# Kept attention in layer 1: GpSimd builds the below-threshold scores from the scores and thresholds themselves, with new signalling from the search and a smaller comparison buffer

A Trainium2 kernel in raw Bass, reviewed for correctness before it was run.

## The reference

~~~python
import numpy as np
import jax
import jax.numpy as jnp
def _softmax(x, axis=-1):
    return jax.nn.softmax(x, axis=axis)
def _gelu(x):
    return jax.nn.gelu(x, approximate=True)
def _silu(x):
    return jax.nn.silu(x)
def _sigmoid(x):
    return jax.nn.sigmoid(x)
def _layernorm(x, axis=-1, eps=1e-05):
    m = jnp.mean(x, axis=axis, keepdims=True)
    v = jnp.var(x, axis=axis, keepdims=True)
    return (x - m) / jnp.sqrt(v + eps)
def _scatter_add(tgt, idx, src, axis=0):
    return tgt.at[idx].add(src)
def _segment_sum(src, seg, n):
    return jax.ops.segment_sum(src, seg, n)
kernel_name = 'mk_lm_tower_d2_tok_ids4096_r4_b8214f'
def setup_inputs(seed: int=0):
    np.random.seed(seed)
    _w = jnp.asarray
    def _rec_inputs():
        import jax
        import jax.numpy as jnp
        _rk = jax.random.key(seed)
        x = jax.random.randint(jax.random.fold_in(_rk, 1), (2, 1024), 0, 12564, jnp.int32)
        return x
    x = _rec_inputs()
    def _L0_tok_setup():
        import jax, jax.numpy as jnp
        import numpy as np
        VOCAB = 50257
        C = 8
        B, T = (4, 1024)
        key = jax.random.key(seed)
        k1, k2, k3 = jax.random.split(key, 3)
        token_ids = jax.random.randint(k1, (B, T), 0, VOCAB)
        dim_embedding = jax.random.normal(k2, (VOCAB, C), dtype=jnp.float32)
        compatibility = jax.random.normal(k3, (C, C), dtype=jnp.float32) * 0.1
        return {'token_ids': token_ids, 'dim_embedding': dim_embedding, 'compatibility': compatibility}
    _L0_tok_all = _L0_tok_setup()
    _L0_tok_in = {k: v for k, v in _L0_tok_all.items() if k in ('dim_embedding', 'compatibility')}
    del _L0_tok_all
    def _L0_attn_setup():
        import jax, jax.numpy as jnp
        import numpy as np
        DIM = 1024
        NUM_HEAD = 32
        NUM_KV_HEAD = 8
        ROPE_THETA = 10000.0
        B, T = (2, 512)
        def apply_rope(x, start_pos=0, theta=ROPE_THETA):
            d = x.shape[-1]
            half = d // 2
            inv_freq = 1.0 / theta ** (jnp.arange(0, half, dtype=jnp.float32) / half)
            pos = jnp.arange(x.shape[1], dtype=jnp.float32) + start_pos
            ang = pos[:, None] * inv_freq[None, :]
            cos = jnp.cos(ang)[None, :, None, :]
            sin = jnp.sin(ang)[None, :, None, :]
            x1, x2 = (x[..., :half], x[..., half:])
            return jnp.concatenate([x1 * cos - x2 * sin, x1 * sin + x2 * cos], axis=-1)
        key = jax.random.key(seed)
        ks = jax.random.split(key, 5)
        scale = 0.02
        X = jax.random.normal(ks[0], (B, T, DIM), dtype=jnp.float32)
        Wq = jax.random.normal(ks[1], (DIM, DIM), dtype=jnp.float32) * scale
        Wk = jax.random.normal(ks[2], (DIM, DIM // NUM_HEAD * NUM_KV_HEAD), dtype=jnp.float32) * scale
        Wv = jax.random.normal(ks[3], (DIM, DIM // NUM_HEAD * NUM_KV_HEAD), dtype=jnp.float32) * scale
        Wo = jax.random.normal(ks[4], (DIM, DIM), dtype=jnp.float32) * scale
        return {'X': X, 'Wq': Wq, 'Wk': Wk, 'Wv': Wv, 'Wo': Wo}
    _L0_attn_all = _L0_attn_setup()
    _L0_attn_in = {k: v for k, v in _L0_attn_all.items() if k in ('Wq', 'Wk', 'Wv', 'Wo')}
    del _L0_attn_all
    def _L0_ffn_setup():
        import jax, jax.numpy as jnp
        import numpy as np
        R = 16
        NUM_EXPERTS = 8
        TOP_K = 2
        LORA_ALPHA = 32
        SCALING = LORA_ALPHA / R
        key = jax.random.key(seed)
        ks = jax.random.split(key, 6)
        d_in, d_out = (1024, 1024)
        x = jax.random.normal(ks[0], (4, 512, d_in), dtype=jnp.float32)
        W_base = jax.random.normal(ks[1], (d_out, d_in), dtype=jnp.float32) * 0.02
        b_base = jax.random.normal(ks[2], (d_out,), dtype=jnp.float32) * 0.02
        W_router = jax.random.normal(ks[3], (NUM_EXPERTS, d_in), dtype=jnp.float32) * 0.01
        A = jax.random.normal(ks[4], (NUM_EXPERTS, R, d_in), dtype=jnp.float32) * 0.02
        B = jax.random.normal(ks[5], (NUM_EXPERTS, d_out, R), dtype=jnp.float32) * 0.02
        return {'x': x, 'W_base': W_base, 'b_base': b_base, 'W_router': W_router, 'A': A, 'B': B}
    _L0_ffn_all = _L0_ffn_setup()
    _L0_ffn_in = {k: v for k, v in _L0_ffn_all.items() if k in ('W_base', 'b_base', 'W_router', 'A', 'B')}
    del _L0_ffn_all
    def _L1_attn_setup():
        import jax, jax.numpy as jnp
        import numpy as np
        H = 32
        HKV = 8
        D = 1024
        HD = D // H
        S = 256
        MASK_OUT = 0.9
        MIN_REMAIN = 128
        THETA = 10000.0
        def rope_tables(seq_len, hd):
            inv_freq = 1.0 / THETA ** (jnp.arange(0, hd, 2, dtype=jnp.float32) / hd)
            t = jnp.arange(seq_len, dtype=jnp.float32)
            freqs = jnp.outer(t, inv_freq)
            emb = jnp.concatenate([freqs, freqs], axis=-1)
            return (jnp.cos(emb), jnp.sin(emb))
        def rotate_half(x):
            x1, x2 = jnp.split(x, 2, axis=-1)
            return jnp.concatenate([-x2, x1], axis=-1)
        def apply_rope(x, cos, sin):
            return x * cos + rotate_half(x) * sin
        key = jax.random.key(seed)
        k0, k1, k2, k3, k4 = jax.random.split(key, 5)
        hidden_states = jax.random.normal(k0, (1, S, D), jnp.float32)
        Wq = jax.random.normal(k1, (D, D), jnp.float32) * 0.02
        Wk = jax.random.normal(k2, (HKV * HD, D), jnp.float32) * 0.02
        Wv = jax.random.normal(k3, (HKV * HD, D), jnp.float32) * 0.02
        Wo = jax.random.normal(k4, (D, D), jnp.float32) * 0.02
        return {'hidden_states': hidden_states, 'Wq': Wq, 'Wk': Wk, 'Wv': Wv, 'Wo': Wo}
    _L1_attn_all = _L1_attn_setup()
    _L1_attn_in = {k: v for k, v in _L1_attn_all.items() if k in ('Wq', 'Wk', 'Wv', 'Wo')}
    del _L1_attn_all
    def _L1_ffn_setup():
        import jax, jax.numpy as jnp
        import numpy as np
        ALPHA = 32
        R = 16
        SCALING = ALPHA / R
        key = jax.random.key(seed)
        k1, k2, k3, k4 = jax.random.split(key, 4)
        B_, S, D = (4, 512, 1024)
        H, r, O = (8, R, 1024)
        x = jax.random.normal(k1, (B_, S, D), dtype=jnp.float32)
        A = jax.random.normal(k2, (H, r, D), dtype=jnp.float32) * 0.02
        Bm = jax.random.normal(k3, (H, O, r), dtype=jnp.float32) * 0.02
        Wr = jax.random.normal(k4, (H, D), dtype=jnp.float32) * 0.02
        br = jnp.zeros((H,), dtype=jnp.float32)
        return {'x': x, 'A': A, 'B': Bm, 'Wr': Wr, 'br': br}
    _L1_ffn_all = _L1_ffn_setup()
    _L1_ffn_in = {k: v for k, v in _L1_ffn_all.items() if k in ('A', 'B', 'Wr', 'br')}
    del _L1_ffn_all
    return {'x': x, 'L0_tok_dim_embedding': _L0_tok_in['dim_embedding'], 'L0_tok_compatibility': _L0_tok_in['compatibility'], 'L0_attn_Wq': _L0_attn_in['Wq'], 'L0_attn_Wk': _L0_attn_in['Wk'], 'L0_attn_Wv': _L0_attn_in['Wv'], 'L0_attn_Wo': _L0_attn_in['Wo'], 'L0_ffn_W_base': _L0_ffn_in['W_base'], 'L0_ffn_b_base': _L0_ffn_in['b_base'], 'L0_ffn_W_router': _L0_ffn_in['W_router'], 'L0_ffn_A': _L0_ffn_in['A'], 'L0_ffn_B': _L0_ffn_in['B'], 'L1_attn_Wq': _L1_attn_in['Wq'], 'L1_attn_Wk': _L1_attn_in['Wk'], 'L1_attn_Wv': _L1_attn_in['Wv'], 'L1_attn_Wo': _L1_attn_in['Wo'], 'L1_ffn_A': _L1_ffn_in['A'], 'L1_ffn_B': _L1_ffn_in['B'], 'L1_ffn_Wr': _L1_ffn_in['Wr'], 'L1_ffn_br': _L1_ffn_in['br']}
def reference(x, L0_tok_dim_embedding, L0_tok_compatibility, L0_attn_Wq, L0_attn_Wk, L0_attn_Wv, L0_attn_Wo, L0_ffn_W_base, L0_ffn_b_base, L0_ffn_W_router, L0_ffn_A, L0_ffn_B, L1_attn_Wq, L1_attn_Wk, L1_attn_Wv, L1_attn_Wo, L1_ffn_A, L1_ffn_B, L1_ffn_Wr, L1_ffn_br):
    import jax
    import jax.numpy as jnp
    def _L0_tok_ref(token_ids, dim_embedding, compatibility):
        import jax, jax.numpy as jnp
        import numpy as np
        VOCAB = 50257
        C = 8
        B, T = (4, 1024)
        dim_probs = jax.nn.softmax(dim_embedding[token_ids], axis=-1)
        compat = jnp.einsum('btc,cd,bsd->bts', dim_probs, compatibility, dim_probs)
        mask_bias = jax.nn.sigmoid(compat) * 2 - 1
        return mask_bias
    def _L0_attn_ref(X, Wq, Wk, Wv, Wo):
        import jax, jax.numpy as jnp
        import numpy as np
        DIM = 1024
        NUM_HEAD = 32
        NUM_KV_HEAD = 8
        ROPE_THETA = 10000.0
        B, T = (2, 512)
        def apply_rope(x, start_pos=0, theta=ROPE_THETA):
            d = x.shape[-1]
            half = d // 2
            inv_freq = 1.0 / theta ** (jnp.arange(0, half, dtype=jnp.float32) / half)
            pos = jnp.arange(x.shape[1], dtype=jnp.float32) + start_pos
            ang = pos[:, None] * inv_freq[None, :]
            cos = jnp.cos(ang)[None, :, None, :]
            sin = jnp.sin(ang)[None, :, None, :]
            x1, x2 = (x[..., :half], x[..., half:])
            return jnp.concatenate([x1 * cos - x2 * sin, x1 * sin + x2 * cos], axis=-1)
        Bs, Ts, C = X.shape
        H, Hkv = (NUM_HEAD, NUM_KV_HEAD)
        dh = C // H
        G = H // Hkv
        Q = apply_rope((X @ Wq).reshape(Bs, Ts, H, dh))
        K = apply_rope((X @ Wk).reshape(Bs, Ts, Hkv, dh))
        V = (X @ Wv).reshape(Bs, Ts, Hkv, dh)
        Qh = Q.transpose(0, 2, 1, 3).reshape(Bs, Hkv, G, Ts, dh)
        Kh = K.transpose(0, 2, 1, 3)
        Vh = V.transpose(0, 2, 1, 3)
        scores = jnp.einsum('bkgtd,bksd->bkgts', Qh, Kh) / jnp.sqrt(jnp.float32(dh))
        causal = jnp.tril(jnp.ones((Ts, Ts), dtype=bool))
        scores = jnp.where(causal[None, None, None], scores, -jnp.inf)
        attn = jax.nn.softmax(scores, axis=-1)
        out = jnp.einsum('bkgts,bksd->bkgtd', attn, Vh)
        out = out.reshape(Bs, H, Ts, dh).transpose(0, 2, 1, 3).reshape(Bs, Ts, C)
        return out @ Wo
    def _L0_ffn_ref(x, W_base, b_base, W_router, A, B):
        import jax, jax.numpy as jnp
        import numpy as np
        R = 16
        NUM_EXPERTS = 8
        TOP_K = 2
        LORA_ALPHA = 32
        SCALING = LORA_ALPHA / R
        orig_shape = x.shape
        d_in = x.shape[-1]
        x_flat = x.reshape(-1, d_in)
        logits = x_flat @ W_router.T
        probs = jax.nn.softmax(logits, axis=-1)
        topk_probs, topk_idx = jax.lax.top_k(probs, TOP_K)
        topk_probs = topk_probs / jnp.sum(topk_probs, axis=-1, keepdims=True)
        onehot = jax.nn.one_hot(topk_idx, NUM_EXPERTS, dtype=x.dtype)
        combine = jnp.einsum('nk,nke->ne', topk_probs, onehot)
        h = jnp.einsum('nd,erd->ner', x_flat, A)
        hw = h * combine[:, :, None]
        expert_out = jnp.einsum('ner,eor->no', hw, B) * SCALING
        base_out = x_flat @ W_base.T + b_base
        out = base_out + expert_out
        return out.reshape(*orig_shape[:-1], W_base.shape[0])
    def _L1_attn_ref(hidden_states, Wq, Wk, Wv, Wo):
        import jax, jax.numpy as jnp
        import numpy as np
        H = 32
        HKV = 8
        D = 1024
        HD = D // H
        S = 256
        MASK_OUT = 0.9
        MIN_REMAIN = 128
        THETA = 10000.0
        def rope_tables(seq_len, hd):
            inv_freq = 1.0 / THETA ** (jnp.arange(0, hd, 2, dtype=jnp.float32) / hd)
            t = jnp.arange(seq_len, dtype=jnp.float32)
            freqs = jnp.outer(t, inv_freq)
            emb = jnp.concatenate([freqs, freqs], axis=-1)
            return (jnp.cos(emb), jnp.sin(emb))
        def rotate_half(x):
            x1, x2 = jnp.split(x, 2, axis=-1)
            return jnp.concatenate([-x2, x1], axis=-1)
        def apply_rope(x, cos, sin):
            return x * cos + rotate_half(x) * sin
        B, Sq, Dm = hidden_states.shape
        dtype = hidden_states.dtype
        neg = jnp.finfo(dtype).min
        q = (hidden_states @ Wq.T).reshape(B, Sq, H, HD).transpose(0, 2, 1, 3)
        k = (hidden_states @ Wk.T).reshape(B, Sq, HKV, HD).transpose(0, 2, 1, 3)
        v = (hidden_states @ Wv.T).reshape(B, Sq, HKV, HD).transpose(0, 2, 1, 3)
        rep = H // HKV
        k = jnp.repeat(k, rep, axis=1)
        v = jnp.repeat(v, rep, axis=1)
        cos, sin = rope_tables(Sq, HD)
        qr = apply_rope(q, cos, sin)
        kr = apply_rope(k, cos, sin)
        draft = jnp.einsum('bhqd,bhkd->bhqk', qr, kr)
        qi = jnp.arange(Sq)
        ki = jnp.arange(Sq)
        causal_future = qi[:, None] < ki[None, :]
        draft = draft + jnp.where(causal_future, neg, jnp.asarray(0.0, dtype))
        num_remain = max(min(Sq, MIN_REMAIN), Sq - int(Sq * MASK_OUT))
        _, draft_indices = jax.lax.top_k(draft, num_remain)
        mask = jnp.full((B, H, Sq, Sq), neg, dtype)
        b_idx = jnp.arange(B)[:, None, None, None]
        h_idx = jnp.arange(H)[None, :, None, None]
        s_idx = jnp.arange(Sq)[None, None, :, None]
        mask = mask.at[b_idx, h_idx, s_idx, draft_indices].set(0.0)
        mask = jnp.where(causal_future[None, None, :, :], neg, mask)
        scores = jnp.einsum('bhqd,bhkd->bhqk', qr, kr) / np.sqrt(HD).astype(np.float32) + mask
        attn = jax.nn.softmax(scores, axis=-1)
        out = jnp.einsum('bhqk,bhkd->bhqd', attn, v)
        out = out.transpose(0, 2, 1, 3).reshape(B, Sq, Dm)
        return out @ Wo.T
    def _L1_ffn_ref(x, A, B, Wr, br):
        import jax, jax.numpy as jnp
        import numpy as np
        ALPHA = 32
        R = 16
        SCALING = ALPHA / R
        H = A.shape[0]
        router_logits = jnp.einsum('bsd,hd->bsh', x, Wr) + br
        scores = H * jax.nn.softmax(router_logits, axis=-1)
        low = jnp.einsum('bsd,hrd->bshr', x, A)
        out = jnp.einsum('bshr,hor,bsh->bso', low, B, scores)
        return SCALING * out
    h = _L0_tok_ref(x, L0_tok_dim_embedding, L0_tok_compatibility)
    h = h + _L0_attn_ref(_layernorm(h, axis=-1), L0_attn_Wq, L0_attn_Wk, L0_attn_Wv, L0_attn_Wo)
    h = h + _L0_ffn_ref(_layernorm(h, axis=-1), L0_ffn_W_base, L0_ffn_b_base, L0_ffn_W_router, L0_ffn_A, L0_ffn_B)
    h = h + _L1_attn_ref(_layernorm(h, axis=-1), L1_attn_Wq, L1_attn_Wk, L1_attn_Wv, L1_attn_Wo)
    h = h + _L1_ffn_ref(_layernorm(h, axis=-1), L1_ffn_A, L1_ffn_B, L1_ffn_Wr, L1_ffn_br)
    return h
_drawn_inputs = setup_inputs
def setup_inputs(seed=0):
    import zlib
    import numpy as np
    out = dict(_drawn_inputs(seed))
    spreads = {'L1_ffn_br': (0.0, 0.278)}
    factors = {'L1_attn_Wq': 4.054, 'L1_attn_Wk': 4.584}
    for name, (base, spread) in spreads.items():
        noise = np.random.default_rng([zlib.crc32(name.encode()), seed]).standard_normal(out[name].shape)
        drawn = base * np.exp(spread * noise) if base else spread * noise
        out[name] = jnp.asarray(drawn.astype(out[name].dtype))
    for name, factor in factors.items():
        out[name] = (out[name] * factor).astype(out[name].dtype)
    return out
~~~

## The kernel before

This version passed the check below.

Parts that the change does not touch are left out, as marked.

~~~python
from contextlib import ExitStack
from itertools import count
import concourse.bass as bass
from concourse import mybir
ALU = mybir.AluOpType
ACT = mybir.ActivationFunctionType
AX_X = mybir.AxisListType.X
F32 = mybir.dt.float32
BF16 = mybir.dt.bfloat16
I32 = mybir.dt.int32
U32 = mybir.dt.uint32
ds = bass.ds
P = 128
B = 2
T = 1024
D = 1024
NT = B * T // P
TT = T // P
KD = D // P
H = 32
HKV = 8
G = H // HKV
DH = D // H
HALF = DH // 2
QK = (H + HKV) * DH
QKV = QK + HKV * DH
NQK = QK // P
SPLITS = 3
Q_PARTS = ((0, 0, 0, 1), (1, 2, 1, 2))
K_PARTS = ((0, 1, 2, 0), (1, 0, 2, 1))
BANK = 512
C = 8
NE = 8
R = 16
ER = NE * R
SCALE = float(DH) ** -0.5
EPS = 1e-5
LORA = 2.0
KEEP = 128
AIM = KEEP - 3.5
MASKED = -1e30
TAKEN = -3e38
SEG = TT * (TT + 1) // 2 * P
NS = 2 * (TT - 1)
PASSES = 5
# ... lines 46 to 79 left out
def token_map(nc, ids, embedding, compat, const, h_dram):
    with ExitStack() as ctx:
        sb = lambda n, s, d=F32: ctx.enter_context(nc.sbuf_tensor(n, s, d))
        ps = lambda n, s: ctx.enter_context(nc.psum_tensor(n, s, F32))
        sem = lambda n: ctx.enter_context(nc.semaphore(n))
# ... lines 85 to 100 left out
        with nc.Block() as block:
            @block.gpsimd
            def _(pool):
                pool.dma_start(idx[:, :], ids).then_inc(ids_in, 16)
                pool.wait_ge(ids_in, 16)
                for j in range(NT):
                    nc.gpsimd.indirect_dma_start(
# ... lines 108 to 172 left out
NUMBERS = count()
# ... lines 174 to 181 left out
def project(nc, tag, w_in, use, w_dram, const, h_dram, qk_dram, v_dram):
    with ExitStack() as ctx:
        sb = lambda n, s, d=F32: ctx.enter_context(nc.sbuf_tensor(tag + n, s, d))
        ps = lambda n, s: ctx.enter_context(nc.psum_tensor(tag + n, s, F32))
        sem = lambda n: ctx.enter_context(nc.semaphore(tag + n))
# ... lines 187 to 201 left out
        ps_qk = ctx.enter_context(nc.psum_tensor(tag + "ps_qk", [P, 3, 2 * BANK], BF16))
# ... lines 203 to 208 left out
        TURNS = chunks(SPLITS * QK, 2 * BANK)
        NQ = len(TURNS)
# ... lines 211 to 213 left out
        with nc.Block() as block:
# ... lines 215 to 299 left out
            def _(act):
# ... lines 301 to 329 left out
                qk_evac(NT - 1, (NT - 1) % 2)
            @block.gpsimd
            def _(pool):
                def step(j, par, first, last):
                    x = rot[:, par, :]
                    hi, mid, lo = (part[:, par, k * QK:(k + 1) * QK] for k in range(SPLITS))
                    if not (isinstance(j, int) and j < 2):
                        pool.wait_ge(qkT_done, j * NQ - NQ)
                    wait_alone(pool, rope_done, j * 3 + 3, const_in, 32)
                    nc.gpsimd.tensor_copy(hi, x)
                    pool.drain()
                    nc.gpsimd.tensor_tensor(x, x, hi, ALU.subtract)
                    pool.drain()
                    nc.gpsimd.tensor_copy(mid, x)
                    pool.drain()
                    nc.gpsimd.tensor_tensor(lo, x, mid, ALU.subtract).then_inc(parts_ready, 1)
                step(0, 0, True, False)
                step(1, 1, False, False)
                with pool.Fori(0, (NT - 4) // 2) as r:
                    for c in (2, 3):
                        step(r * 2 + c, c % 2, False, False)
# ... lines 351 to 353 left out
            def _(dve):
                def norm(j, par):
                    if isinstance(j, int):
                        dve.wait_ge(h_in[par], 16 * (j // 2 + 1))
                    else:
                        dve.wait_ge(h_in[par], (j - par) * 8 + 16)
                    if not (isinstance(j, int) and j < 2):
# ... lines 361 to 363 left out
                def rotate(j, par, n):
                    heads = (BANK if n < 2 else QK - 2 * BANK) // DH
                    a, e = n * BANK, n * BANK + heads * DH
                    dve.wait_ge(qkv_done, j * 3 + n + 1)
# ... lines 368 to 372 left out
                    pos = (j % TT) * (2 * DH)
                    def table(at, size):
                        return rope[:, ds(pos + at, size)].unsqueeze(1).to_broadcast([P, heads, size])
                    nc.vector.tensor_tensor(y, x, table(0, DH), ALU.mult)
                    nc.vector.tensor_tensor(z[:, :, 0:HALF], x[:, :, HALF:DH], table(DH, HALF), ALU.mult)
                    nc.vector.tensor_tensor(z[:, :, HALF:DH], x[:, :, 0:HALF], table(DH + HALF, HALF), ALU.mult)
                    dve.drain()
                    nc.vector.tensor_tensor(rot[:, par, a:e], rot[:, par, a:e], half[:, n, 0:e - a],
                                            ALU.add).then_inc(rope_done, 1)
                def step(j, par, first, last):
                    if not last:
# ... lines 384 to 398 left out
                step(NT - 1, (NT - 1) % 2, False, True)
def load_queries_keys(sp, gi, q, k, qk_dram, arrived, wait=None):
    g, b = gi % HKV, gi // HKV
    q_at, k_at, t_at = g * P, g * DH + H * DH, b * T
    if wait is not None:
        wait()
    for x in range(2):
        for r in range(4):
# ... lines 407 to 409 left out
            sp.dma_start(k[rows, x, :], qk_dram[ds(k_at + K_PARTS[x][r] * QK, DH), ds(t_at, T)]).then_inc(arrived, 16)
def load_values(sp, gi, v, v_dram, arrived, wait=None):
    g, b = gi % HKV, gi // HKV
    v_at = g * (NT * DH) + b * (TT * DH)
    if wait is not None:
        wait()
    sp.dma_start(v, v_dram[:, ds(v_at, TT * DH)]).then_inc(arrived, 16)
# ... lines 417 to 421 left out
def attention(nc, const, qk_dram, v_dram, o_dram):
    GROUPS = B * HKV
    STEPS = 2 * G * TT
    CHUNKS = [c for i in range(TT) for c in [(i, a) for a, _ in chunks((i + 1) * P)]]
    NC = len(CHUNKS)
    with ExitStack() as ctx:
        sb = lambda n, s, d=F32: ctx.enter_context(nc.sbuf_tensor("a0_" + n, s, d))
        ps = lambda n, s: ctx.enter_context(nc.psum_tensor("a0_" + n, s, F32))
        sem = lambda n: ctx.enter_context(nc.semaphore("a0_" + n))
# ... lines 431 to 444 left out
        LOADED = 16 * 17
# ... lines 446 to 454 left out
        PLAN = list(steps())
        IC = 2 * G * NC
        with nc.Block() as block:
# ... lines 458 to 478 left out
            def _(pe):
                pe.wait_ge(const_ready, 1)
                with pe.Fori(0, GROUPS // 2) as it:
# ... lines 482 to 494 left out
                    def evacuated(n):
                        if n % 2 == 0:
                            pe.wait_ge(probT_act, it * (IC // 2) + (n // 2 + 1))
                        else:
                            pe.wait_ge(probT_dve, it * (IC // 2) + (n // 2 + 1))
                    def turn(s, unit, i, mine):
# ... lines 501 to 528 left out
            def _(act):
                with act.Fori(0, GROUPS // 2) as it:
                    def exps(s, unit, i, mine):
# ... lines 532 to 535 left out
                        nc.scalar.activation(prob[:, s % 2, 0:w], ps_s[:, s % 2, 0:w], ACT.Exp, scale=SCALE,
                                             bias=shift[:, s % 16:s % 16 + 1],
                                             accum_out=total[:, unit % 2, i:i + 1]).then_inc(exp_done, 1)
                    def evac(s, unit, i, mine):
                        for n, a, w in mine:
# ... lines 541 to 549 left out
            def _(dve):
# ... lines 551 to 553 left out
                with dve.Fori(0, GROUPS // 2) as it:
                    def maxima(s, unit, i, mine):
# ... lines 556 to 558 left out
                        dve.drain()
                        nc.vector.tensor_scalar(shift[:, c:c + 1], top[:, c:c + 1], -SCALE, None,
                                                ALU.mult).then_inc(shift_ready, 1)
                    def evac(s, unit, i, mine):
# ... lines 563 to 576 left out
                    maxima(*PLAN[0])
                    for s in range(STEPS):
                        if s + 1 < STEPS:
                            maxima(*PLAN[s + 1])
                        evac(*PLAN[s])
                        if s % TT == 2 and s > TT:
                            normalise(s // TT - 1)
                    normalise(2 * G - 1)
def kept_attention(nc, const, qk_dram, v_dram, o_dram):
    PAIRS = B * H // 2
    PPG = G // 2
    TILES = [(m, i) for m in range(2) for i in range(TT)]
    RANKED = [(m, i) for m, i in TILES if i]
    CH = [(n, m, i, a, w) for n, (m, i, a, w) in enumerate(
        (m, i, a, w) for m, i in TILES for a, w in chunks((i + 1) * P))]
    NC = len(CH)
    with ExitStack() as ctx:
        sb = lambda n, s, d=F32: ctx.enter_context(nc.sbuf_tensor("a1_" + n, s, d))
        ps = lambda n, s: ctx.enter_context(nc.psum_tensor("a1_" + n, s, F32))
        sem = lambda n: ctx.enter_context(nc.semaphore("a1_" + n))
        ident, bias_f = sb("ident", [P, P]), sb("bias_f", [P, P])
        ident_b, bias_b = sb("ident_b", [P, P], BF16), sb("bias_b", [P, P], BF16)
        table = sb("table", [P, 5, NS])
        iota = sb("iota", [P, 8])
        q, k, v = sb("q", [P, 2, G, T], BF16), sb("k", [P, 2, T], BF16), sb("v", [P, TT * DH])
        x = sb("x", [P, 2, 2 * SEG])
        prob = sb("prob", [P, 2, 2 * SEG])
        probT = sb("probT", [P, 2, T])
        o = sb("o", [P, TT, G * DH])
        sign = sb("sign", [P, SEG], BF16)
        above = sb("above", [P, 3, T], BF16)
        below = sb("below", [P, 2, T])
        top, shift = sb("top", [P, 2, 2 * TT]), sb("shift", [P, 2, 2 * TT])
        total, inv = sb("total", [P, 2, 2 * TT]), sb("inv", [P, 2 * TT])
        stats, mv = sb("stats", [P, NS, 6]), sb("mv", [P, NS, 2])
        var, var_h, tmp, rs, dev = (sb(n, [P, NS]) for n in ("var", "var_h", "tmp", "rs", "dev"))
        state = sb("state", [P, 2, 4, NS])
        bracket = sb("bracket", [P, 2, 2, 2, NS])
        side = sb("side", [P, 2, NS], I32)
        span, new, open_ = sb("span", [P, 2, NS]), sb("new", [P, NS]), sb("open", [P, NS], I32)
        miss, miss2 = sb("miss", [P, NS]), sb("miss2", [P, NS])
        exact = sb("exact", [P, NS])
        rank, nine = sb("rank", [P, NS]), sb("nine", [P, NS, 9])
        hot, pick = sb("hot", [P, NS, 8]), sb("pick", [P, NS, 8])
        limit, follow = sb("limit", [P, NS]), sb("follow", [P, NS])
        fail, failT = sb("fail", [P, 32]), sb("failT", [P, 32])
        fail2, fail2T, flag, any_flag = sb("fail2", [P, 32]), sb("fail2T", [P, 32]), sb("flag", [P, 32], I32), sb("any", [P, 1], I32)
        quadrants = sb("quadrants", [1, 4], I32)
        best, floor = sb("best", [P, 8]), sb("floor", [P, 1])
        ps_s, ps_t, ps_o = ps("ps_s", [P, 2, 2 * BANK]), ps("ps_t", [P, 3, BANK]), ps("ps_o", [P, 2 * TT, DH])
        const_in, const_ready = sem("const_in"), sem("const_ready")
        qk_in, v_in, o_out = sem("qk_in"), sem("v_in"), sem("o_out")
        s_done, x_ready = sem("s_done"), sem("x_ready")
        t_ready, signs_done = sem("t_ready"), sem("signs_done")
        exp_done, prob_ready = sem("exp_done"), sem("prob_ready")
        above_ready, below_ready, nine_ready = sem("above_ready"), sem("below_ready"), sem("nine_ready")
        turn_done, probT_ready, pv_done, o_ready = sem("turn_done"), sem("probT_ready"), sem("pv_done"), sem("o_ready")
        def ps_seg(m, i):
            return m * SEG + off(i)
        def stages(s):
            return dict(score=s + 1 < PAIRS, search=0 <= s < PAIRS, keep=0 <= s - 1 < PAIRS, value=0 <= s - 2 < PAIRS)
        ALL = dict(score=True, search=True, keep=True, value=True)
        FIRST_LOOP, LOOPS = 4, (PAIRS - 6) // 2
        RANK_ORDER = [*range(0, TT - 2), TT - 1, TT - 2, *range(TT + 1, NS), TT]
        def over_slots(eng, slot):
            for s in range(-1, FIRST_LOOP):
                slot(s, s % 2, stages(s))
            with eng.Fori(0, LOOPS) as r:
                for c in (0, 1):
                    slot(r * 2 + (FIRST_LOOP + c), c, ALL)
            for s in range(FIRST_LOOP + 2 * LOOPS, PAIRS + 2):
                slot(s, s % 2, stages(s))
        def share(seq, part, parts):
            return seq[len(seq) * part // parts:len(seq) * (part + 1) // parts]
        with nc.Block() as block:
            @block.sync
            def _(sp):
                sp.dma_start(ident[:, :], const["ident"]).then_inc(const_in, 16)
                sp.dma_start(bias_f[:, :], const["causal"]).then_inc(const_in, 16)
                sp.dma_start(table[:, :, :], const["search"].rearrange("p (a n) -> p a n", a=5)).then_inc(const_in, 16)
                sp.dma_start(iota[:, :], const["iota"][:, 0:8]).then_inc(const_in, 16)
                load_queries_keys(sp, 0, q[:, :, :, :], k[:, :, :], qk_dram, qk_in)
                load_values(sp, 0, v[:, :], v_dram, v_in)
                def load_next(g):
                    load_queries_keys(sp, g + 1, q[:, :, :, :], k[:, :, :], qk_dram, qk_in,
                                      lambda: wait_alone(sp, s_done, g * (4 * TT) + 4 * TT, const_in, 64))
# ... lines 663 to 676 left out
            def _(pe):
                pe.wait_ge(const_ready, 1)
                def slot(s, par, st):
# ... lines 680 to 693 left out
                    def turn(n, m, i, a, w):
                        if not (isinstance(s, int) and s == 2 and n < 3):
                            pe.wait_ge(probT_ready, (s - 2) * NC + (n - 2))
                        for c in range(0, w, P):
                            at = ps_seg(m, i) + a + c
                            mm = nc.tensor.transpose(ps_t[:, n % 3, c:c + P], prob[:, par, at:at + P], ident[:, :])
                        mm.then_inc(turn_done, 1)
                    def values(n):
# ... lines 702 to 726 left out
            def _(act):
                def slot(s, par, st):
# ... lines 729 to 732 left out
                    EVAC_PASSES = 2
# ... lines 734 to 741 left out
                    def count(p):
# ... lines 743 to 745 left out
                        for n, (m, i) in enumerate(RANKED):
                            at, w = ps_seg(m, i), (i + 1) * P
                            if n == TT - 1:
                                act.drain()
                            ins = nc.scalar.activation(sign[:, off(i):off(i) + w], x[:, par, at:at + w], ACT.Sign, scale=-1.0,
                                                       bias=state[:, par, 0, n:n + 1], accum_out=state[:, par, 2, n:n + 1])
                            if n < NS - 1:
                                evacs(p * NS + n)
                        ins.then_inc(signs_done, 1)
                        evacs(p * NS + NS - 1)
                    def exps(n, y):
                        m, i = TILES[n]
                        at, w = ps_seg(m, i), (i + 1) * P
                        if i:
                            ins = nc.scalar.activation(prob[:, y, at:at + w], x[:, y, at:at + w], ACT.Exp, scale=SCALE,
                                                       bias=shift[:, y, n:n + 1])
                        else:
                            ins = nc.scalar.activation(prob[:, y, at:at + w], x[:, y, at:at + w], ACT.Exp, scale=SCALE,
                                                       bias=shift[:, y, n:n + 1], accum_out=total[:, y, n:n + 1])
                        ins.then_inc(exp_done, 1)
                    EXPS = {2: range(0, TT + 3), 3: range(TT + 3, 2 * TT)}
                    for p in range(PASSES):
                        if st["search"]:
                            count(p)
                        else:
                            for n in range(NS):
                                evacs(p * NS + n)
                        if st["search"] and p in EXPS:
                            if p == 2 and not (isinstance(s, int) and s < 2):
                                act.wait_ge(o_ready, s - 1)
                            for n in EXPS[p]:
                                exps(n, par)
                over_slots(act, slot)
            @block.gpsimd
            def _(pool):
                def slot(s, par, st):
                    y = 1 - par
                    def mask_above(c):
                        n = RANK_ORDER[c]
                        m, i = RANKED[n]
                        at, w = ps_seg(m, i), (i + 1) * P
                        out = below[:, c % 2, 0:w]
                        wait_alone(pool, above_ready, (s - 1) * NS + (c + 1), const_in, 64)
                        if not (isinstance(s, int) and s == 1 and c < 2):
                            wait_alone(pool, nine_ready, (s - 1) * NS + (c - 1), const_in, 64)
                        nc.gpsimd.tensor_scalar(out, above[:, c % 3, 0:w], MASKED, 0.0, ALU.mult, ALU.add)
                        pool.drain()
                        nc.gpsimd.tensor_tensor(out, out, x[:, y, at:at + w], ALU.add).then_inc(below_ready, 1)
                    if st["keep"]:
                        for c in range(NS):
                            mask_above(c)
                over_slots(pool, slot)
            @block.vector
            def _(dve):
                dve.wait_ge(const_in, 64)
                nc.vector.tensor_copy(ident_b[:, :], ident[:, :])
                nc.vector.tensor_copy(bias_b[:, :], bias_f[:, :]).then_inc(const_ready, 1)
                nc.vector.memset(fail[:, :], 0.0)
                nc.vector.memset(fail2[:, :], 0.0)
                nc.vector.memset(floor[:, :], MASKED)
                dve.drain()
                quantile, per_sign, aim, sign_low, sign_high = (table[:, k_, :] for k_ in range(5))
                for z in range(2):
                    for c in (1, 3):
                        nc.vector.tensor_copy(state[:, z, c, :], aim)
                def slot(s, par, st):
                    y = 1 - par
                    t, signs = state[:, par, 0, :], state[:, par, 2, :]
                    def start(z):
                        t0 = state[:, z, 0, :]
                        dve.drain()
                        for n, (m, i) in enumerate(RANKED):
                            at = ps_seg(m, i)
                            step = 1 if i == 1 else 2 if i < 4 else 4
                            nc.vector.bn_stats(stats[:, n, :], x[:, z, at:at + i * P:step])
                        nc.vector.tensor_scalar(shift[:, z, :], top[:, z, :], -SCALE, None, ALU.mult)
                        dve.drain()
                        for n in range(NS):
                            nc.vector.bn_aggr(mv[:, n, :], stats[:, n, :])
                        dve.drain()
                        nc.vector.tensor_scalar(var[:, :], mv[:, :, 1], 1e-20, None, ALU.add)
                        nc.vector.tensor_scalar(var_h[:, :], mv[:, :, 1], 1e-20, -0.5, ALU.add, ALU.mult)
                        dve.drain()
                        inv_sqrt(nc, dve, var[:, :], var_h[:, :], tmp[:, :], rs[:, :], 1)
# ... lines 830 to 832 left out
                        nc.vector.scalar_tensor_tensor(out=bracket[:, z, 0, 0, :], in0=dev[:, :], scalar=-2.5,
                                                       in1=mv[:, :, 0], op0=ALU.mult, op1=ALU.add)
                        nc.vector.tensor_copy(bracket[:, z, 0, 1, :], sign_low)
                        for m in range(2):
# ... lines 837 to 839 left out
                        dve.drain()
                        nc.vector.tensor_tensor(tmp[:, :], tmp[:, :], mv[:, :, 0], ALU.add)
                        nc.vector.tensor_tensor(dev[:, :], dev[:, :], per_sign, ALU.mult)
                        dve.drain()
                        nc.vector.tensor_tensor(t0, tmp[:, :], bracket[:, z, 1, 0, :], ALU.min).then_inc(t_ready, 1)
                    def narrow(p):
                        low, span_t, span_s = bracket[:, par, 0, :, :], span[:, 0, :], span[:, 1, :]
                        dve.wait_ge(signs_done, s * PASSES + (p + 1))
                        nc.vector.tensor_tensor(side[:, :, :], state[:, par, 2:4, :], state[:, par, 1:3, :], ALU.is_lt)
                        nc.vector.tensor_tensor(miss[:, :], signs, aim, ALU.subtract)
                        dve.drain()
                        nc.vector.copy_predicated(bracket[:, par, :, 0, :], side[:, :, :],
                                                  t.unsqueeze(1).to_broadcast([P, 2, NS]))
                        nc.vector.copy_predicated(bracket[:, par, :, 1, :], side[:, :, :],
                                                  signs.unsqueeze(1).to_broadcast([P, 2, NS]))
                        nc.vector.tensor_tensor(miss2[:, :], miss[:, :], miss[:, :], ALU.mult)
                        if p == 0:
                            nc.vector.tensor_tensor(new[:, :], miss[:, :], dev[:, :], ALU.mult)
                            dve.drain()
                            nc.vector.tensor_scalar(open_[:, :], miss2[:, :], 7.2 ** 2, None, ALU.is_gt)
                            nc.vector.tensor_tensor(new[:, :], new[:, :], t, ALU.add)
                            dve.drain()
                            nc.vector.tensor_tensor(new[:, :], new[:, :], bracket[:, par, 1, 0, :], ALU.min)
                            dve.drain()
                            nc.vector.tensor_tensor(new[:, :], new[:, :], low[:, 0, :], ALU.max)
                        else:
                            dve.drain()
                            nc.vector.tensor_tensor(span[:, :, :], low, bracket[:, par, 1, :, :], ALU.subtract)
                            nc.vector.tensor_tensor(new[:, :], low[:, 1, :], aim, ALU.subtract)
                            nc.vector.tensor_scalar(open_[:, :], miss2[:, :], 7.2 ** 2, None, ALU.is_gt)
                            dve.drain()
                            nc.vector.reciprocal(rs[:, :], span_s)
                            nc.vector.tensor_tensor(new[:, :], new[:, :], span_t, ALU.mult)
                            dve.drain()
                            nc.vector.tensor_tensor(new[:, :], new[:, :], rs[:, :], ALU.mult)
                            dve.drain()
                            nc.vector.tensor_tensor(new[:, :], low[:, 0, :], new[:, :], ALU.subtract)
                        dve.drain()
                        ins = nc.vector.copy_predicated(t, open_[:, :], new[:, :])
                        if p < PASSES - 1:
                            ins.then_inc(t_ready, 1)
                    def count_above(c):
                        n = RANK_ORDER[c]
                        m, i = RANKED[n]
                        at, w = ps_seg(m, i), (i + 1) * P
                        nc.vector.tensor_scalar(above[:, c % 3, 0:w], x[:, y, at:at + w], state[:, y, 0, n:n + 1], None,
                                                ALU.is_ge, ALU.add,
                                                accum_out=exact[:, n:n + 1]).then_inc(above_ready, 1)
                    def nine_below(c):
                        n = RANK_ORDER[c]
                        w = (RANKED[n][1] + 1) * P
                        wait_alone(dve, below_ready, (s - 1) * NS + (c + 1), const_in, 64)
                        nc.vector.max(nine[:, n, 1:9], below[:, c % 2, 0:w]).then_inc(nine_ready, 1)
                    def rank_some(first, last):
                        for c in range(first, last):
                            count_above(c)
                            if c >= 2:
                                nine_below(c - 2)
                    def choose():
                        tl = state[:, y, 0, :]
                        nc.vector.tensor_scalar(rank[:, :], exact[:, :], -1.0, float(KEEP), ALU.mult, ALU.add)
                        nc.vector.tensor_copy(nine[:, :, 0], tl)
                        dve.drain()
                        nc.vector.tensor_tensor(hot[:, :, :], iota[:, :].unsqueeze(1).to_broadcast([P, NS, 8]),
                                                rank[:, :].unsqueeze(2).to_broadcast([P, NS, 8]), ALU.is_equal)
                        dve.drain()
                        nc.vector.tensor_tensor(pick[:, :, :], hot[:, :, :], nine[:, :, 0:8], ALU.mult)
                        dve.drain()
                        nc.vector.tensor_reduce(limit[:, :], pick[:, :, :], AX_X, ALU.add)
                        nc.vector.tensor_tensor(hot[:, :, :], hot[:, :, :], nine[:, :, 1:9], ALU.mult)
                        dve.drain()
                        nc.vector.tensor_reduce(follow[:, :], hot[:, :, :], AX_X, ALU.add)
                        dve.drain()
                        nc.vector.tensor_tensor(fail[:, 0:NS], follow[:, :], limit[:, :], ALU.is_lt)
                        dve.drain()
                        nc.vector.tensor_scalar(fail[:, 0:NS], fail[:, 0:NS], -1.0, 1.0, ALU.mult, ALU.add)
                        dve.drain()
                        nc.vector.transpose(failT[:, :], fail[:, :])
# ... lines 918 to 933 left out
                    def select_exactly(n):
                        m, i = RANKED[n]
                        at, w = ps_seg(m, i), (i + 1) * P
                        left, lost = below[:, 0, 0:w], below[:, 1, 0:w].bitcast(I32)
                        nc.vector.tensor_copy(left, x[:, y, at:at + w])
                        dve.drain()
                        with dve.Fori(0, KEEP // 8):
# ... lines 941 to 944 left out
                            dve.drain()
                        nc.vector.tensor_scalar(lost, left, TAKEN / 2, None, ALU.is_gt)
                        nc.vector.memset(limit[:, n:n + 1], MASKED / 2)
                        dve.drain()
                        nc.vector.copy_predicated(x[:, y, at:at + w], lost, floor[:, :].to_broadcast([P, w]))
                        dve.drain()
                    def keep(n):
# ... lines 952 to 954 left out
                        r = RANKED.index((m, i))
                        at, w = ps_seg(m, i), (i + 1) * P
                        if n == 1:
                            dve.wait_ge(exp_done, (s - 1) * (2 * TT) + 2 * TT)
                        nc.vector.scalar_tensor_tensor(out=prob[:, y, at:at + w], in0=x[:, y, at:at + w],
                                                       scalar=limit[:, r:r + 1], in1=prob[:, y, at:at + w],
                                                       op0=ALU.is_ge, op1=ALU.mult,
                                                       accum_out=total[:, y, n:n + 1]).then_inc(prob_ready, 1)
                    def fetch(n):
                        m, i = TILES[n]
                        at, w = ps_seg(m, i), (i + 1) * P
                        dve.wait_ge(s_done, (s + 1) * (2 * TT) + (n + 1))
                        nc.vector.tensor_scalar(x[:, y, at:at + w], ps_s[:, n % 2, 0:w], 1.0, None, ALU.mult, ALU.max,
                                                accum_out=top[:, y, n:n + 1]).then_inc(x_ready, 1)
                    def keep_and_fetch(tiles):
                        for first in tiles[::2]:
# ... lines 971 to 977 left out
                    def normalise():
# ... lines 979 to 981 left out
                        for m in range(2):
                            c = (2 * par + m) * DH
                            ins = nc.vector.tensor_tensor(
                                o[:, :, c:c + DH], ps_o[:, m * TT:(m + 1) * TT, :],
                                inv[:, m * TT:(m + 1) * TT].unsqueeze(2).to_broadcast([P, TT, DH]), ALU.mult)
                        ins.then_inc(o_ready, 1)
                    def exact_where_needed():
                        with dve.If_ne(raised(any_flag), 0):
# ... lines 990 to 996 left out
                    RANKS = [(0, TT - 1), (TT - 1, NS - 1), (NS - 1, NS), (0, 0), (0, 0)]
                    KEEPS = [(), (), range(0, 4), range(4, 14), range(14, 2 * TT)]
# ... lines 999 to 1019 left out
def mixture(nc, tag, w_in, use, wo_dram, ar_dram, b_dram, base_dram, bias_dram, const, h_dram, o_dram, out_dram):
    top2 = base_dram is not None
    AR = ER + NE
    with ExitStack() as ctx:
        sb = lambda n, s, d=F32: ctx.enter_context(nc.sbuf_tensor(tag + n, s, d))
        ps = lambda n, s: ctx.enter_context(nc.psum_tensor(tag + n, s, F32))
        sem = lambda n: ctx.enter_context(nc.semaphore(tag + n))
        ident = sb("ident", [P, P])
        iota = sb("iota", [P, NE])
        wo = sb("wo", [P, KD, D])
        base = sb("base", [P, KD, D]) if top2 else None
        ar = sb("ar", [P, KD, AR])
        bT = sb("bT", [P, D])
        bias = sb("bias", [P, D if top2 else NE])
        o, h, y = sb("o", [P, 2, D]), sb("h", [P, 2, D]), sb("y", [P, 2, D])
        hn = sb("hn", [P, D])
# ... lines 1036 to 1040 left out
        weight = sb("weight", [P, NE])
        expd, best, at, at_f = sb("expd", [P, NE]), sb("best", [P, 8]), sb("at", [P, 8], U32), sb("at_f", [P, 2])
        part = sb("part", [P, 2])
        ps_wo, ps_y, ps_t = ps("ps_wo", [P, D]), ps("ps_y", [P, D]), ps("ps_t", [P, D])
# ... lines 1045 to 1053 left out
        with nc.Block() as block:
            @block.sync
            def _(sp):
# ... lines 1057 to 1066 left out
                if top2:
                    sp.dma_start(base[:, :, :], base_dram.rearrange("(k p) n -> p k n", p=P)).then_inc(base_in, 16)
                def store(j, par, at):
                    wait_alone(sp, y_ready, j + 1, const_in, 16)
                    sp.dma_start(out_dram[ds(at, P), :],
                                 y[:, par, :]).then_inc(y_out[par], 16)
                def step(j, par):
                    next_at, at = j * P + 2 * P, j * P
                    wait_alone(sp, oT_done, j + 1, const_in, 16)
                    sp.dma_start(o[:, par, :], o_dram[ds(next_at, P), :]).then_inc(o_in[par], 16)
                    store(j, par, at)
                    sp.dma_start(h[:, par, :], h_dram[ds(next_at, P), :]).then_inc(h_in[par], 16)
                with sp.Fori(0, NT // 2 - 1) as r:
# ... lines 1080 to 1162 left out
            def _(act):
# ... lines 1164 to 1179 left out
                def step(j, par, first, last):
# ... lines 1181 to 1185 left out
                    nc.scalar.activation(expd[:, :], logit[:, :], ACT.Exp, bias=neg[:, :],
                                         accum_out=total[:, :]).then_inc(exp_done, 1)
                    if not last:
                        row_evac(j + 1)
# ... lines 1190 to 1194 left out
            def _(dve):
                def residual(j, par):
                    dve.wait_ge(h_in[par], (j - par) * 8 + 16)
                    for n, (a, w) in enumerate(chunks(D)):
                        dve.wait_ge(wo_done, j * 2 + (n + 1))
                        m = nc.vector.tensor_tensor(h[:, par, a:a + w], ps_wo[:, a:a + w], h[:, par, a:a + w], ALU.add)
                        if n == 1:
                            m.then_inc(added, 1)
# ... lines 1203 to 1208 left out
                def route(j, par):
                    dve.wait_ge(a_done, j + 1)
                    if top2:
                        nc.vector.tensor_copy(logit[:, :], ps_a[:, ER:AR])
                    else:
                        nc.vector.tensor_tensor(logit[:, :], ps_a[:, ER:AR], bias[:, 0:NE], ALU.add)
                    dve.drain()
                    nc.vector.tensor_reduce(top[:, :], logit[:, :], AX_X, ALU.max)
                    dve.drain()
                    nc.vector.tensor_scalar(neg[:, :], top[:, :], -1.0, None, ALU.mult).then_inc(neg_ready, 1)
                    dve.wait_ge(exp_done, j + 1)
                    if top2:
# ... lines 1221 to 1249 left out
                def finish(j, par):
# ... lines 1251 to 1255 left out
                    dve.wait_ge(y_done, j + 1)
                    nc.vector.tensor_tensor(y[:, par, :], ps_y[:, :], h[:, par, :], ALU.add).then_inc(y_ready, 1)
                def step(j, par, first, last):
                    if not first:
# ... lines 1260 to 1267 left out
def constants():
# ... lines 1269 to 1277 left out
    tile = np.tile(np.arange(1, TT), 2)[None, :]
# ... lines 1279 to 1292 left out
def build(nc, t, out, const):
    dram = lambda n, s, d=F32: nc.dram_tensor(n, s, d, kind="Internal").ap()
# ... lines 1295 to 1297 left out
    with ExitStack() as ctx:
        w_in = [ctx.enter_context(nc.semaphore(f"w_in{k}")) for k in range(KD)]
# ... lines 1300 to 1306 left out
def kernel(**inputs):
# ... lines 1308 to 1330 left out
    for group, aps in ((arrays, taps), (consts, tabs)):
        for name, a in group.items():
            a = np.ascontiguousarray(a)
            feed[f"in_{name}"] = a
            aps[name] = nc.dram_tensor(f"in_{name}", a.shape, mybir.dt.from_np(a.dtype), kind="ExternalInput").ap()
    out = nc.dram_tensor("out_0", (B, T, D), F32, kind="ExternalOutput").ap()
# ... lines 1337 to 1340 left out
~~~

## The change

In the layer-1 top-128 search, GpSimd used to wait for each 0/1 comparison tile that VectorE wrote, and turned it into a mask. Now GpSimd makes the comparison itself, from `x` and the final threshold in `state`, so for these inputs it needs only one signal per pair: `last_ready`, raised by the last `narrow`. GpSimd can then run ahead of VectorE's counting. VectorE still counts with `accum_out`, so `above` becomes a throwaway output and drops from three buffers to two.

~~~diff
--- before.py
+++ after.py
@@ -603,9 +603,9 @@
         prob = sb("prob", [P, 2, 2 * SEG])
         probT = sb("probT", [P, 2, T])
         o = sb("o", [P, TT, G * DH])
         sign = sb("sign", [P, SEG], BF16)
-        above = sb("above", [P, 3, T], BF16)
+        above = sb("above", [P, 2, T], BF16)
         below = sb("below", [P, 2, T])
         top, shift = sb("top", [P, 2, 2 * TT]), sb("shift", [P, 2, 2 * TT])
         total, inv = sb("total", [P, 2, 2 * TT]), sb("inv", [P, 2 * TT])
         stats, mv = sb("stats", [P, NS, 6]), sb("mv", [P, NS, 2])
@@ -628,9 +628,9 @@
         qk_in, v_in, o_out = sem("qk_in"), sem("v_in"), sem("o_out")
         s_done, x_ready = sem("s_done"), sem("x_ready")
         t_ready, signs_done = sem("t_ready"), sem("signs_done")
         exp_done, prob_ready = sem("exp_done"), sem("prob_ready")
-        above_ready, below_ready, nine_ready = sem("above_ready"), sem("below_ready"), sem("nine_ready")
+        last_ready, below_ready, nine_ready = sem("last_ready"), sem("below_ready"), sem("nine_ready")
         turn_done, probT_ready, pv_done, o_ready = sem("turn_done"), sem("probT_ready"), sem("pv_done"), sem("o_ready")
         def ps_seg(m, i):
             return m * SEG + off(i)
         def stages(s):
@@ -784,12 +784,13 @@
                         n = RANK_ORDER[c]
                         m, i = RANKED[n]
                         at, w = ps_seg(m, i), (i + 1) * P
                         out = below[:, c % 2, 0:w]
-                        wait_alone(pool, above_ready, (s - 1) * NS + (c + 1), const_in, 64)
+                        if c == 0:
+                            wait_alone(pool, last_ready, s, const_in, 64)
                         if not (isinstance(s, int) and s == 1 and c < 2):
                             wait_alone(pool, nine_ready, (s - 1) * NS + (c - 1), const_in, 64)
-                        nc.gpsimd.tensor_scalar(out, above[:, c % 3, 0:w], MASKED, 0.0, ALU.mult, ALU.add)
+                        nc.gpsimd.tensor_scalar(out, x[:, y, at:at + w], state[:, y, 0, n:n + 1], MASKED, ALU.is_ge, ALU.mult)
                         pool.drain()
                         nc.gpsimd.tensor_tensor(out, out, x[:, y, at:at + w], ALU.add).then_inc(below_ready, 1)
                     if st["keep"]:
                         for c in range(NS):
@@ -877,15 +878,16 @@
                         dve.drain()
                         ins = nc.vector.copy_predicated(t, open_[:, :], new[:, :])
                         if p < PASSES - 1:
                             ins.then_inc(t_ready, 1)
+                        else:
+                            ins.then_inc(last_ready, 1)
                     def count_above(c):
                         n = RANK_ORDER[c]
                         m, i = RANKED[n]
                         at, w = ps_seg(m, i), (i + 1) * P
-                        nc.vector.tensor_scalar(above[:, c % 3, 0:w], x[:, y, at:at + w], state[:, y, 0, n:n + 1], None,
-                                                ALU.is_ge, ALU.add,
-                                                accum_out=exact[:, n:n + 1]).then_inc(above_ready, 1)
+                        nc.vector.tensor_scalar(above[:, c % 2, 0:w], x[:, y, at:at + w], state[:, y, 0, n:n + 1], None,
+                                                ALU.is_ge, ALU.add, accum_out=exact[:, n:n + 1])
                     def nine_below(c):
                         n = RANK_ORDER[c]
                         w = (RANKED[n][1] + 1) * P
                         wait_alone(dve, below_ready, (s - 1) * NS + (c + 1), const_in, 64)
~~~

## The check

The check is the build for the chip, then a run in the instruction-level simulator with its race detector on. The run must end, and the outputs must be finite and agree with the reference within bounds. The ways it can end:

A. it passes
B. a data race: two accesses to the same memory (SBUF, PSUM or DRAM) that nothing orders, a PSUM bank conflict among them
C. a semaphore race: a wait that different increments can meet, or an increment or clear that is not ordered with a wait and can change what the wait sees
D. deadlock or hang: instructions wait on each other for ever, whether the build finds the cycle, the simulator stops, or the run times out
E. NaN or inf turns up in an output or on the way
F. wrong values: finite, but they differ from the reference by more than the check allows
G. a read of memory that was never written or still holds another tile's data, or an access out of bounds
H. the build refuses the kernel: no space, an operand or instruction that the hardware rules do not allow, or a check of the builder such as low-precision accumulation
I. the chip stops the program with an error

## The review, before the run

**Least trusted: `above`, now `[P, 2, T]`.** Nothing reads it any more, so the only conflict left is VectorE's own writes. `count_above(c)` and `count_above(c + 2)` write the same bytes. `rank_some` issues count 0, count 1, count 2, nine 0, count 3, nine 1, and so on.

- Between count 0 and count 2 there is no drain and no wait. For c = 0, 1, 2 the `RANK_ORDER` widths are 256, 384 and 512, so columns 0:256 of buffer 0 are written twice.
- In steady state, the last wait before count(c+2) is in nine(c-1), which needs mask(c-1).
- mask(c-1) waited for nine(c-3), which followed count(c-1) on VectorE.
- So count(c+2) is known to follow count(c-1), three back, but not count(c), two back. Three buffers would be ordered by this chain; two are not.
- The old version had three buffers and a chain through `above_ready`, mask(c) and nine(c) that put count(c) before count(c+3).

Whether this matters depends on the detector counting two undrained writes by one engine as a conflict. The kernel suggests that it does. ACT's `sign` output is also scratch, yet it has a separate range for each `i`, and `if n == TT - 1: act.drain()` stands exactly where the second head starts to rewrite those ranges. Write-after-write is the only dependency that drain can serve. The skill's VectorE page says the pipeline flush between VectorE instructions is not a data-visibility fence. Values would not suffer, because the bytes are never read.

**`last_ready` counts: safe.** `narrow(PASSES - 1)` increments once in each search slot 0..31. Before slot s's last narrow there are s increments, and GpSimd waits for s. The final keep slot, s = 32, waits for 32, and 32 arrive. Only VectorE increments it.

**`state[:, y, 0]` and `x[:, y]`: safe.** Pair s-1 was fetched and narrowed before the increment. While GpSimd reads parity y, `narrow` writes parity `par`. The later `fetch` and `start` on y come after the ranking, whose `nine_below` waits cover every GpSimd read through `below_ready`.

**`below`: safe.** mask(c) waits for nine(c-2), also across slots: c = 0 needs (s-1)·14 - 1. `select_exactly` also writes `below`. It must precede the keeps of pass 2, so it is before the previous slot's last `narrow`, and `last_ready` covers it.

**`exact` into `choose`: safe.** It no longer has `above_ready` behind it. nine(13) waits for mask(13), which waited for nine(11), which follows count(13). A later compute instruction's increment covers earlier compute on its engine: the passing code relies on this with its single `signs_done` increment after 14 activations.

**Deadlock: none found.** mask(0) depends on the previous slot. mask(c) for c ≥ 2 depends on nine(c-2), which VectorE issues after count(c) without needing mask(c).

**Numerics: safe.** `is_ge` then `mult` by -1e30 gives -1e30 or a signed zero, and adding `x` gives what the old path gave. The comparison uses the same fp32 score and threshold as the count.

**Build: small risk.** GpSimd now takes a `[P, 1]` fp32 pointer scalar and a comparison. All operands are in SBUF and start at partition 0. SBUF use goes down.

Chances: A 27%, B 62%, C 1%, D 2%, E 1%, F 2%, G 1%, H 3%, I 1%.

Forecast: B.

## The result

The version failed with a data race.

~~~text
RaceCondition: Single-core race (core 0)
WRITE(a1_above) without proper synchronization with prior op WRITE(a1_above) which is DVE instruction #3220, but this WRITE is only synchronized with DVE instructions through #3219.
Prior Instruction I-11164 : DVE TensorScalarPtr out=[dt.bfloat16@a1_above_set:[[2048, 128], [1, 256]], dt.float32@a1_exact_set:[[14, 128], [1, 1]]] in=[dt.float32@a1_x_set+128:[[18432, 128], [1, 256]], dt.float32@a1_state_set:[[112, 128], [1, 1]]] op0=AluOpType.is_ge reverse0=False op1=AluOpType.add reverse1=False apply_transpose=False is_tensor_scalar_addr=False is_scalar_tensor_tensor=False is_tensor_tensor_scan=False negate_second_output=False 
Current Instruction I-11166 : DVE TensorScalarPtr out=[dt.bfloat16@a1_above_set:[[2048, 128], [1, 512]], dt.float32@a1_exact_set+2:[[14, 128], [1, 1]]] in=[dt.float32@a1_x_set+768:[[18432, 128], [1, 512]], dt.float32@a1_state_set+2:[[112, 128], [1, 1]]] op0=AluOpType.is_ge reverse0=False op1=AluOpType.add reverse1=False apply_transpose=False is_tensor_scalar_addr=False is_scalar_tensor_tensor=False is_tensor_tensor_scan=False negate_second_output=False 
~~~

## The repair

A later version passed the same check. Against the failing version:

~~~diff
--- before.py
+++ after.py
@@ -891,18 +891,19 @@
                         n = RANK_ORDER[c]
                         w = (RANKED[n][1] + 1) * P
                         wait_alone(dve, below_ready, (s - 1) * NS + (c + 1), const_in, 64)
                         nc.vector.max(nine[:, n, 1:9], below[:, c % 2, 0:w]).then_inc(nine_ready, 1)
                     def rank_some(first, last):
                         for c in range(first, last):
                             count_above(c)
                             if c >= 2:
                                 nine_below(c - 2)
+                            dve.drain()
                     def choose():
                         tl = state[:, y, 0, :]
                         nc.vector.tensor_scalar(rank[:, :], exact[:, :], -1.0, float(KEEP), ALU.mult, ALU.add)
                         nc.vector.tensor_copy(nine[:, :, 0], tl)
                         dve.drain()
                         nc.vector.tensor_tensor(hot[:, :, :], iota[:, :].unsqueeze(1).to_broadcast([P, NS, 8]),
                                                 rank[:, :].unsqueeze(2).to_broadcast([P, NS, 8]), ALU.is_equal)
                         dve.drain()
                         nc.vector.tensor_tensor(pick[:, :, :], hot[:, :, :], nine[:, :, 0:8], ALU.mult)
~~~

## Why

The fault is the reuse of `above` by VectorE with nothing that orders the two writes. `above = sb("above", [P, 2, T], BF16)` leaves two buffers, and `count_above(c)` writes `above[:, c % 2, 0:w]`. In `rank_some`, `nine_below(c - 2)` is called only for `c >= 2`, and only after `count_above(c)`. The sequence is therefore count 0, count 1, count 2, nine 0, count 3, nine 1.

The message fits counts 0 and 2. The prior write has 256 columns, `exact` column 0 and `x` offset 128, so n = 0, i = 1. The current write has 512 columns, `exact` column 2 and `x` offset 768 = 128 · (1 + 2 + 3), so n = 2, i = 3. `RANK_ORDER` begins 0, 1, 2, so these are c = 0 and c = 2. The `x` and `state` offsets are those of y = 0, which fits s = 1, the first slot with keep work; the message does not name the slot. Both writes start at the first byte of buffer 0 and overlap in columns 0:256. Between them stands only count 1, which neither waits nor drains. Hence the order reaches "only" to #3219, the instruction just before the prior write.

Later pairs inside one call of `rank_some` are no better. Before count(c+2) the last wait is in nine(c-1), which needs mask(c-1). For c >= 3 that mask waited for nine(c-3), which follows count(c-1) on VectorE; for smaller c it waited for nothing from this slot. Count(c) is outside that chain.

In the version before, two things held. There were three buffers, so count 3 was the first to rewrite count 0's bytes. Before count 3, `nine_below(0)` waited for mask 0, and mask 0 waited on `above_ready`, which count 0 raised. The change removed both. By reading, either removal alone leaves a gap:

- With two buffers and the old semaphore, count 2 would still follow count 1 directly.
- With three buffers and no `above_ready`, mask 0 waits only for `last_ready` and the previous slot's nines, so count 3 would not be ordered after count 0.

No run of either variant is shown.

The repair is one line: `dve.drain()` at the end of each trip of the loop in `rank_some`. Count c is now complete before count c+1 is issued, so it is complete before count c+2 rewrites its buffer. This is a real order on the engine, so it cures the reported race and does not merely hide it. It orders more than is needed: two buffers need one drain between count(c) and count(c+2). The drain in the trip c = 13 also lies between the last count and `choose`, if the calls stand in the order of `RANKS`.

The repair leaves `last_ready`, GpSimd's own comparison and the two buffers as they were. They pass in the repaired version, so none of them is a fault that the check sees once the drain is there.

The failing run shows one report. It does not show whether `exact` would have been found ordered into `choose` without the drain, nor what the extra drains cost in time.

## On a chip

In the printed lines nothing reads `above` after the change, and the two instructions write different columns of `exact`, so the order in which the scratch bytes land cannot change a result; by that, only the checker objects. This rests on the code; no chip run is shown. The Trainium skill's VectorE page does report stale reads between consecutive VectorE instructions with no semaphore between them; one intervening VectorE instruction removed them in its measurement. A buffer with a reader would need its own check.

## The review in hindsight

The review forecast B and named the buffer, the engine and the pair that the tool reported. The deciding step was "Between count 0 and count 2 there is no drain and no wait", with the widths that make columns 0:256 overlap. Its doubt whether the detector objects to two writes by one engine was weighed from the code, by ACT's drain before its `sign` ranges are rewritten, and the run settled it.

One statement holds for the steady state but not for the start of a slot: "Three buffers would be ordered by this chain; two are not." The chain was traced for the steady state only. At the start of a slot, count 3 follows nine 0, which needs mask 0, and mask 0 waits on `last_ready` and on nines of the previous slot. That does not place count 0 before count 3. Going back to three buffers would by this reading have left a gap, which the review's sentence does not mention.

## What to carry to other kernels

When a consumer stops reading a buffer and its semaphore is removed, look for what else that semaphore ordered. Here it also kept the producer's own rewrites of the buffer apart. On VectorE, ScalarE or GpSimd, a scratch output that nobody reads still needs a drain, or a wait that covers the first write, before the same engine writes it again, or the race detector can report write against write; a wait that merely stands between the two writes may not cover the first. Trace the first trips of a rotation separately, since the waits that serve the steady state may not have begun.
